# A change to a kernel

A Trainium2 kernel in raw Bass. Each change is traced through the code before it is run; then its result is given, and at the end why.

## The inputs

From the reference program:

~~~python
kernel_name = 'mk_early_fusion_d1_tok_img256_r4_eae486'
~~~

The reference program's inputs, by name, type and shape:

~~~text
x: float32 [32, 1, 64, 64]
txt: float32 [32, 128, 64]
L0_tok_weight: float32 [1600, 64]
L0_tok_bias: float32 [64]
L0_attn_Wq: float32 [64, 64]
L0_attn_Wk: float32 [64, 64]
L0_attn_Wv: float32 [64, 64]
L0_ffn_hl_w: float32 [4, 16, 64]
L0_ffn_hl_b: float32 [4, 16]
L0_ffn_wq: float32 [4, 4, 16, 16]
L0_ffn_wk: float32 [4, 16, 16]
L0_ffn_wv: float32 [4, 16, 16]
L0_ffn_gate_w: float32 [4, 4, 64]
L0_ffn_gate_b: float32 [4, 4]
L0_ffn_ln_g: float32 [16]
L0_ffn_ln_b: float32 [16]
L0_ffn_fc1_w: float32 [16, 16]
L0_ffn_fc1_b: float32 [16]
L0_ffn_fc2_w: float32 [16, 16]
L0_ffn_fc2_b: float32 [16]
L0_ffn_fnorm_g: float32 [16]
L0_ffn_fnorm_b: float32 [16]
L0_ffn_fgate_w: float32 [4, 64]
~~~

## The kernel

This version passes the check below. Parts that the changes do not touch are left out, as marked.

~~~python
import numpy as np
from contextlib import ExitStack
import concourse.bass as bass
from concourse import mybir
F32 = mybir.dt.float32
BF16 = mybir.dt.bfloat16
ALU = mybir.AluOpType
ACT = mybir.ActivationFunctionType
AX = mybir.AxisListType.X
B = 32
NTOK = 4
NTXT = 128
S = NTOK + NTXT
D = 64
NH, NE, HD = 4, 4, 16
HP = 32
PH, PW, STEP = 64, 25, 12
PW2 = (PW + 1) // 2
P = 128
MAIN = 128
TAIL = S - MAIN
DUO = 2
# ... lines 23 to 25 left out
NMASK = P + 2 * NE * P + S + DUO * TAIL
TILES = B + 1
ARENA = 14080
BUFS = 3
STACKS = 4
# ... lines 31 to 36 left out
HALF = QCOLS // 2
PCOLS = HALF + S
# ... lines 39 to 45 stand in the diff
CA = {}
C128 = {}
C64 = {}
def _columns(table, *parts):
    at = 0
    for name, n in parts:
        table[name] = (at, at + n)
        at += n
# ... lines 54 to 62 stand in the diff
CB = 8
CHUNKS = B // CB
# ... lines 65 to 82 stand in the diff
    def at(self, g, name):
        return g * len(self.order) + (self.order.index(name) + 1)
# ... lines 85 to 87 left out
V1 = Marks("sum inv gs g2 mix half mixed y")
V5 = Marks("z y2")
# ... lines 90 to 95 left out
    def at(self, name):
        return self.order.index(name) + 1
# ... lines 98 to 101 left out
class Chain:
    def __init__(self, eng, sem, base=0):
        self.eng, self.sem, self.base, self.n = eng, sem, base, 0
    def mark(self, ins):
        ins.then_inc(self.sem, 1)
        self.n += 1
# ... lines 108 to 114 stand in the diff
            return ctx.enter_context(nc.sbuf_tensor(name, shape, dt))
        def sem(name):
            return ctx.enter_context(nc.semaphore(name))
        arena = sb("arena", [P, ARENA])
        class Carve:
            def __init__(self, store, size):
                self.store, self.size, self.at = store, size, 0
            def take(self, rows, *shape):
# ... lines 123 to 128 left out
                    return a
                return a.rearrange("p (%s) -> p %s" % (" ".join(names), " ".join(names)), **dict(zip(names[1:], shape[1:])))
# ... lines 131 to 137 stand in the diff
            return k128[0:rows, a:b]
        def w(name):
            a, b = C64[name]
            return k64[:, a:b]
# ... lines 142 to 144 left out
        ident = ca_("ident")
# ... lines 146 to 229 left out
        sx_t = sb("sx_t", [P, B, TAIL])
        nz_t = sb("nz_t", [P, B, TAIL])
        u_tail = sb("u_tail", [P, NE, B, TAIL])
# ... lines 233 to 239 stand in the diff
        pT = late2.take(P, NH, NE * P)
        u_sb = late2.take(P, QCOLS)
        late = Carve(arena, ARENA)
# ... lines 243 to 256 stand in the diff
                self.lg = then(P, n, NE * NH)
                self.gm = then(P, n, NH)
                self.ginv = then(P, n, NH)
                self.g2 = then(P, n * NE * NH)
                self.om = then(P, n * NE, D)
                self.omh = then(P, n, 2, D)
                self.mixed = then(P, n, D)
                self.y = then(P, n, D)
                self.ysq = then(P, n, D)
                self.yn = then(P, n, D)
# ... lines 267 to 274 stand in the diff
                self.hp = then(P, n * NH, NH)
                self.hg = then(P, n, NH)
                self.hm = then(P, n)
                self.hinv = then(P, n)
        below = Carve(arena, B * D)
# ... lines 280 to 301 stand in the diff
        s_k64 = sem("s_k64")
        s_mk = sem("s_mk")
# ... lines 304 to 307 left out
        s_late = sem("s_late")
# ... lines 309 to 348 left out
        s_w2c = sem("s_w2c")
# ... lines 350 to 357 left out
        s_resid = sem("s_resid")
# ... lines 359 to 384 left out
        s_oc = sem("s_oc")
# ... lines 386 to 389 left out
        s_v1 = sem("s_v1")
# ... lines 391 to 395 left out
        s_fxT = sem("s_fxT")
        s_fc1 = sem("s_fc1")
# ... lines 398 to 403 stand in the diff
        s_csq2 = sem("s_csq2")
        s_cvar2 = sem("s_cvar2")
# ... lines 406 to 409 left out
        s_v8 = sem("s_v8")
        s_c_out = sem("s_c_out")
# ... lines 412 to 426 stand in the diff
            return v.rearrange("p (k j r) -> p k j r", j=DUO, r=DROWS)
        def duo_at(s):
# ... lines 429 to 436 left out
        def _(sp):
            sp.dma_start(xs2[0:PH], x.rearrange("b c r w -> r (b c) w")).then_inc(s_x_in, 16)
            for q in range(CHUNKS):
                rows = slice(q * CB, (q + 1) * CB)
                sp.dma_start(text[:, rows, :], txt[rows, :, :].rearrange("b t d -> t b d")).then_inc(s_txt[q], 16)
            def send_h1(i):
                if i == 0:
                    sp.wait_ge(s_h1, GROUPS)
                cols = slice(i * GB, (i + 1) * GB)
                sp.dma_start(h1c[NTOK:P, cols, :], h1t[0:P - NTOK, cols, :]).then_inc(s_h1_in, 16)
            def send_part(b, part, ready):
                p = b % BUFS
                sp.wait_ge(ready, b + 1)
                for i in range(PAIRS):
                    rows = slice(i * HD, (i + 1) * HD)
                    if Q_PART[i] == part:
                        sp.dma_start(qstack[b % STACKS][rows], parts[p][:, part, 0:HALF]).then_inc(stack_in[b % STACKS], 16)
                    if K_PART[i] == part:
                        sp.dma_start(kstack[b % STACKS][rows], parts[p][0:P:2, part, HALF:PCOLS]).then_inc(stack_in[b % STACKS], 16)
            def send_high(b):
                if b >= STACKS:
                    sp.wait_ge(s_p2, NH * (b - STACKS + 1))
# ... lines 459 to 462 left out
            def send_m(b):
                p = b % BUFS
                sp.wait_ge(s_mev, b + 1)
# ... lines 466 to 473 stand in the diff
                    first = min(first, B - 1)
                    sp.dma_start(out[first:first + n, 0:MAIN, :].rearrange("b t d -> t b d"), res[:, 0:n, :]).then_inc(s_c_out, 16)
            for b in range(BUFS):
                send_high(b)
                send_rest(b)
            def step_b(s):
                if BUFS <= s + 2 < B:
# ... lines 481 to 490 stand in the diff
            for s in range(LAST_STEP + 1):
                step_b(s)
            for part in DRAIN:
                if part is not None and part[1] == 8:
                    send_out(part[0])
            sp.wait_ge(s_c_out, 16 * (CGROUPS + 1))
        @block.gpsimd
        def _(pool):
            pool.dma_start(tokw_sb[:], tokw).then_inc(s_w_in, 16)
# ... lines 500 to 570 left out
            def c_affine(g):
# ... lines 572 to 575 left out
                pool.tensor_tensor(u.fo_g, u.fo, c("fn_g").unsqueeze(1).broadcast_to([P, u.n, D]), ALU.mult).then_inc(s_fo, 1)
                pool.wait_ge(s_fo, 2 * g + 1)
                pool.tensor_tensor(u.fo_b, u.fo_g, c("fn_b").unsqueeze(1).broadcast_to([P, u.n, D]), ALU.add).then_inc(s_fo, 1)
            def send_token(i):
                if i == 0:
                    pool.wait_ge(s_h1, GROUPS)
                    pool.wait_ge(s_kv, KV.at("h1"))
                if i < TAIL:
                    pool.dma_start(h1c[i:P:TAIL, B, :], h1t[P - NTOK + i:P - NTOK + i + 1]).then_inc(s_h1_tok, 16)
                else:
                    n = i - TAIL
                    pool.dma_start(h1c[n:n + 1, 0:B, :], h1k[n:P:NTOK, :]).then_inc(s_h1_tok, 16)
            def own_ends(p):
# ... lines 589 to 591 left out
                pool.tensor_tensor(pt_end[:], pt_row[:, MAIN:S].unsqueeze(1).broadcast_to([P, DUO, TAIL]),
                                   whose.rearrange("p (j t) -> p j t", j=DUO), ALU.mult).then_inc(s_end, 1)
            def step_b(s):
                if duo_at(s) is not None:
# ... lines 596 to 603 stand in the diff
                if BUFS <= s + 2 < B:
                    low(s + 2)
                g = c_at(s, 2)
# ... lines 607 to 634 left out
        def _(act):
# ... lines 636 to 649 left out
            def exps(g):
                for odd in range(2):
# ... lines 652 to 655 left out
                    for k in range(PAIRS_G):
                        act.activation(probs[g % 2][:, 2 * k + odd, :], banks[2 * (g % 2) + odd][:, k * S:(k + 1) * S], ACT.Exp,
                                       bias=nmax[g % 2][:, 2 * odd + k:2 * odd + k + 1]).then_inc(s_e, 1)
# ... lines 659 to 677 left out
            def sx_out(g):
                act.wait_ge(s_hl, g + 1)
                act.activation(sx_of(g * GB, GB).rearrange("p (k o t) -> p o k t", o=2, t=S)[:, :, :, NTOK:S],
                               banks[5][:, :].rearrange("p (o k t) -> p o k t", o=2, t=P), ACT.Identity,
                               bias=c("hl_b")).then_inc(s_hlc, 1)
# ... lines 683 to 705 left out
            def tok_sx():
                act.wait_ge(s_kp, KP.at("hl"))
                act.wait_ge(s_cst, 16 * N_CST)
                act.activation(sxT[:].rearrange("p (b t) -> p b t", t=S)[:, :, 0:NTOK],
                               banks[6][:, 0:P].rearrange("p (b n) -> p b n", n=NTOK), ACT.Identity,
                               bias=c("hl_b")).then_inc(s_ka, 1)
            def high(b):
                act.wait_ge(s_proj, b + 1)
                if b >= BUFS:
                    act.wait_ge(stack_in[(b - BUFS) % STACKS], 16 * SENDS * rounds(b - BUFS))
                act.activation(parts[b % BUFS][:, 0, :], proj_bank(b)[:, 0:PCOLS], ACT.Copy).then_inc(s_high, 1)
            def mid(b):
                act.wait_ge(s_rest, b + 1)
                act.activation(parts[b % BUFS][:, 1, :], rest[:], ACT.Copy).then_inc(s_mid, 1)
            act.wait_ge(s_k64, 16)
            act.activation(warm[:, 0:1], w("tok_b"), ACT.Gelu)
            for c_ in range(CHUNKS):
                square1(c_)
# ... lines 724 to 730 stand in the diff
            tok_out()
# ... lines 732 to 738 left out
            for s in range(STEPS):
                if s == 5:
                    act.wait_ge(s_cst, 16 * N_CST)
# ... lines 742 to 771 left out
            def tail_probs(p):
# ... lines 773 to 776 left out
                act.activation(ptT4[:], banks[7][0:DUO * TAIL, S + P:S + 2 * P], ACT.Copy).then_inc(s_ttc, 1)
            def m_out(b):
                act.wait_ge(s_mT, b + 1)
                if b > 0:
                    act.wait_ge(m_in[(b - 1) % STACKS], 16 * rounds(b - 1))
# ... lines 782 to 787 left out
            def values_out(b):
                act.wait_ge(s_val, b + 1)
                if b >= BUFS:
                    act.wait_ge(s_ut, (b - BUFS) // DUO + 1)
                ins = act.activation(va[b % BUFS][:, :, 0:HD], banks[6][:, 0:D].rearrange("t (n d) -> t n d", n=NH), ACT.Copy)
                if b % DUO == 1:
                    ins = act.activation(va_t[b // DUO % 2][:, :, 0:HD],
                                         banks[6][0:DUO * TAIL, D:2 * D].rearrange("t (n d) -> t n d", n=NH), ACT.Copy)
                ins.then_inc(s_vals, 1)
# ... lines 797 to 803 stand in the diff
                u = unit(g)
                act.wait_ge(s_v0, V0.at(g, "sub"))
                act.activation(u.lg, u.lg, ACT.Exp).then_inc(s_gexp, 1)
            def c_square1(g):
                u = unit(g)
                act.wait_ge(s_v1, V1.at(g, "y"))
                if reused(g):
                    act.wait_ge(s_cvar1, g)
                act.activation(u.ysq, u.y, ACT.Square, scale=float(HD) ** -0.5).then_inc(s_csq1, 1)
            def c_fxT(g):
                u = unit(g)
# ... lines 815 to 833 stand in the diff
                act.activation(u.ysq2, b5[:, :, 0:D], ACT.Square, scale=float(HD) ** -0.5).then_inc(s_csq2, 1)
            def c_hexp(g):
                u = unit(g)
                act.wait_ge(s_v7, V7.at(g, "sub"))
                act.activation(u.hg, u.hg, ACT.Exp).then_inc(s_hexp, 1)
            def c_part(s, k, do):
                g = c_at(s, k)
                if g is not None:
                    do(g)
            def step_b(s):
# ... lines 844 to 849 stand in the diff
                    high(s + 2)
                if p is not None:
# ... lines 852 to 862 left out
                    values_out(s)
# ... lines 864 to 875 stand in the diff
                elif k == 1:
                    c_square1(g)
                elif k == 3:
                    c_fxT(g)
# ... lines 880 to 885 stand in the diff
            def split_tails():
# ... lines 887 to 900 left out
        def _(dve):
            dve.memset(gmat2[:], 0.0).then_inc(s_late, 1)
            for p in range(BUFS):
                dve.memset(va[p][:], 1.0).then_inc(s_late, 1)
            for p in range(2):
                dve.memset(va_t[p][:], 1.0).then_inc(s_late, 1)
            for p in range(STACKS):
                dve.memset(kstack[p][ROWS:ROWS + PARTS, :, :], -1.0).then_inc(s_late, 1)
            dve.wait_ge(s_gm, 1)
# ... lines 910 to 919 stand in the diff
                return v.unsqueeze(2).broadcast_to([P, n, D])
            def center1(c_):
# ... lines 922 to 924 left out
                src = text[:, CB * c_:CB * (c_ + 1), :]
                a = ch.mark(dve.tensor_reduce(nsum1[:], src, axis=AX, op=ALU.add, negate=True))
                ch.need(a)
                dve.scalar_tensor_tensor(xn1[c_], spread(nsum1[:], CB), 1.0 / D, src, ALU.mult, ALU.add).then_inc(s_xc1, 1)
# ... lines 929 to 933 left out
            def scale1(c_):
                dve.wait_ge(s_rs1, c_ + 1)
                dve.tensor_tensor(xn1[c_], xn1[c_], spread(rstd1[c_ % 2][:], CB), ALU.mult).then_inc(s_xn1, 1)
            def v_out(c_, bank):
                dve.wait_ge(s_v, c_ + 1)
                dve.tensor_scalar(v_all[:, CB * c_:CB * (c_ + 1), 0:D], bank[:, :].rearrange("p (b d) -> p b d", d=D),
                                  float(D) ** -0.5, None, ALU.mult).then_inc(s_vc, 1)
# ... lines 941 to 956 left out
            def center2(g):
# ... lines 958 to 960 left out
                src = h1t[:, GB * g:GB * (g + 1), :]
# ... lines 962 to 1033 left out
            def take_rest(b):
# ... lines 1035 to 1037 left out
                dve.tensor_tensor(rest[:], proj_bank(b)[:, 0:PCOLS], parts[b % BUFS][:, 0, :], ALU.subtract).then_inc(s_rest, 1)
            def consts():
                dve.wait_ge(s_mk, 16)
                dve.tensor_copy(masks_sb[:], masks_f).then_inc(s_late, 1)
# ... lines 1042 to 1047 stand in the diff
                dve.tensor_copy(sx_rep[:], tails[:, 0:NH, :].unsqueeze(2).broadcast_to([P, NH, B, TAIL])).then_inc(s_rep, 1)
            center1(0)
# ... lines 1050 to 1131 left out
            def mask_tail(p):
# ... lines 1133 to 1135 left out
                two = slice(p * DUO, (p + 1) * DUO)
                dve.tensor_tensor(u_tail[:, :, two, :].rearrange("p e j t -> p j e t"),
                                  banks[7][:, S + 2 * P:S + 2 * P + DUO * DROWS].rearrange("p (j e t) -> p j e t", j=DUO, e=NE),
                                  nz_t[:, two, :].unsqueeze(2).broadcast_to([P, DUO, NE, TAIL]), ALU.mult).then_inc(s_utc, 1)
# ... lines 1140 to 1149 left out
            def c_gates1(g):
                u = unit(g)
# ... lines 1152 to 1158 stand in the diff
                need("rden")
                dve.tensor_tensor(u.pl.rearrange("p a (e n) -> p a e n", e=NE), o[:, :, D + NH:OC].rearrange("p a (e n) -> p a e n", e=NE),
                                  u.rden.unsqueeze(2).broadcast_to([P, u.n * NE, NE, NH]), ALU.mult).then_inc(s_v0, 1)
# ... lines 1162 to 1171 left out
            def c_mix(g):
                u = unit(g)
                def need(name):
                    dve.wait_ge(s_v1, V1.at(g, name))
                l4 = u.lg.rearrange("p t (e n) -> p t e n", e=NE)
                dve.wait_ge(s_gexp, g + 1)
                dve.tensor_reduce(u.gm, by_head(u.lg), axis=AX, op=ALU.add).then_inc(s_v1, 1)
                need("sum")
                dve.reciprocal(u.ginv, u.gm).then_inc(s_v1, 1)
                need("inv")
                dve.tensor_tensor(l4, l4, gates(u, u.ginv), ALU.mult).then_inc(s_v1, 1)
                need("gs")
                dve.tensor_tensor(u.g2, u.lg.rearrange("p t f -> p (t f)"), u.rden.rearrange("p a n -> p (a n)"), ALU.mult).then_inc(s_v1, 1)
                need("g2")
                dve.tensor_tensor(u.om.rearrange("p a (n d) -> p a n d", n=NH),
                                  tiles_of(g).rearrange("p t e f -> p (t e) f")[:, :, 0:D].rearrange("p a (n d) -> p a n d", n=NH),
                                  u.g2.rearrange("p (a n) -> p a n", n=NH).unsqueeze(3).broadcast_to([P, u.n * NE, NH, HD]),
                                  ALU.mult).then_inc(s_v1, 1)
                need("mix")
                o4 = u.om.rearrange("p (t e) d -> p t e d", e=NE)
                dve.tensor_tensor(u.omh, o4[:, :, 0:2], o4[:, :, 2:4], ALU.add).then_inc(s_v1, 1)
                need("half")
                dve.tensor_tensor(u.mixed, u.omh[:, :, 0], u.omh[:, :, 1], ALU.add).then_inc(s_v1, 1)
                need("mixed")
# ... lines 1196 to 1202 stand in the diff
            def spread(u, rs):
                return rs.unsqueeze(2).broadcast_to([P, u.n * NH, HD])
# ... lines 1205 to 1210 left out
            def c_norm1(g):
                u = unit(g)
                dve.wait_ge(s_crs1, 2 * g + 2)
                if reused(g):
                    dve.wait_ge(s_turn1, g)
                dve.tensor_tensor(u.yn.rearrange(heads, n=NH), u.y.rearrange(heads, n=NH), spread(u, u.rs_1), ALU.mult).then_inc(s_cyn1, 1)
# ... lines 1217 to 1232 stand in the diff
                u = unit(g)
                dve.wait_ge(s_csq2, g + 1)
# ... lines 1235 to 1237 left out
            def c_head_gates(g):
# ... lines 1239 to 1246 left out
                dve.tensor_tensor(u.hp.rearrange("p (t n) m -> p t n m", n=NH), u.yh[:, :, D:YC].rearrange("p t (n m) -> p t n m", n=NH),
                                  rs.rearrange("p (t n) m -> p t n m", n=NH), ALU.mult).then_inc(s_v7, 1)
# ... lines 1249 to 1278 left out
            def c_part(s, k, do):
                g = c_at(s, k)
                if g is not None:
                    do(g)
            def step_b(s):
# ... lines 1284 to 1304 left out
                if duo_at(s + 1) is not None:
                    tail_max(duo_at(s + 1))
# ... lines 1307 to 1322 stand in the diff
                    mask_out(B - 1)
                else:
                    drain(*part)
        @block.tensor
# ... lines 1327 to 1334 stand in the diff
            for i in range(PW2):
                mm = pe.matmul(banks[7][0:D, 0:P], tokw_sb[:, i, :], xs2[:, :, 2 * i:2 * i + STEP * (NTOK - 1) + 1:STEP],
# ... lines 1337 to 1344 left out
            def make_z(c_, bank):
                pe.wait_ge(s_txc, c_ + 1)
                pe.matmul(bank[:, :], gmat2[:], xnT[:, 4 * c_:4 * c_ + 4, 0:P], start=True, stop=True).then_inc(s_z, 1)
# ... lines 1348 to 1435 left out
            def tok_turned():
                pe.wait_ge(s_ka, KA.at("gelu"))
                pe.transpose(banks[7][:, P:P + D], tokT[:], ident[0:D, 0:D]).then_inc(s_kp, 1)
            def tok_keys():
                pe.wait_ge(s_kv, KV.at("xn"))
                pe.transpose(banks[7][:, 2 * P:3 * P], k_xn[:].rearrange("p o d -> p (o d)"), ident).then_inc(s_kp, 1)
            def tok_z():
                pe.wait_ge(s_kv, KV.at("xTt"))
                pe.matmul(banks[7][:, 3 * P:3 * P + D], gmat2[:], xnT[:, :, P:S], start=True, stop=True)
                pe.matmul(banks[7][:, 3 * P + D:4 * P], k_xnT[:], w("wv"), start=True, stop=True).then_inc(s_kp, 1)
            def tok_v():
                pe.wait_ge(s_zc, 2)
                for g in range(GROUPS):
                    n = NTOK * GB
# ... lines 1450 to 1456 stand in the diff
            turn_tokens(2, banks[2])
            turn_tokens(3, banks[3])
# ... lines 1459 to 1470 left out
            for s in range(STEPS):
# ... lines 1472 to 1490 left out
                if s == 5:
                    pe.wait_ge(s_kv, KV.at("xn2"))
                    pe.transpose(banks[6][0:D, 0:P], k_xn2[:], ident).then_inc(s_kp, 1)
                if s == 6:
# ... lines 1495 to 1501 stand in the diff
                if s == 10:
# ... lines 1503 to 1518 left out
            def pass1(b, k):
# ... lines 1520 to 1526 left out
                bank = banks[k % 2]
                blocks = range(NH * NE // 2) if k == 0 else range((k - 1) * NE, k * NE)
                first, keys = (0, LH) if k == 0 else (MAIN, MAIN)
# ... lines 1530 to 1539 left out
            def pass2(b, n):
# ... lines 1541 to 1547 left out
                bank = banks[2 + n % 2]
# ... lines 1549 to 1554 left out
            def weigh_b(b):
                pe.wait_ge(s_ex, NH * (b + 1))
                pe.wait_ge(s_vals, b + 1)
                if b > 0:
                    pe.wait_ge(s_oc, b)
                for n in range(NH):
                    mm = pe.matmul(banks[4][HP * n:HP * (n + 1), :], va[b % BUFS][:, n, :], pT[:, n, :], start=True, stop=True)
                mm.then_inc(s_av, 1)
            def turn_out(i):
# ... lines 1564 to 1568 left out
                bank = banks[0] if i == TAIL_TILE else banks[4]
                for e in range(NE):
                    src = u_sb[:, (e // 2) * HALF + e % 2:(e // 2 + 1) * HALF:2] if i != TAIL_TILE else u_tail[:, e].rearrange("p b t -> p (b t)")
                    mm = pe.matmul(bank[:, e * OC:(e + 1) * OC], src, c("wo")[:, e * OC:(e + 1) * OC], start=True, stop=True)
                mm.then_inc(s_tT, 1)
            def tail_scores(b):
# ... lines 1575 to 1583 left out
                for n in range(NH):
                    rows = slice(HP * n, HP * (n + 1))
# ... lines 1586 to 1614 left out
            def c_turn1(g, s):
# ... lines 1616 to 1623 stand in the diff
                pe.wait_ge(s_fxT, g + 1)
# ... lines 1625 to 1642 stand in the diff
                    c_turn1(g, B + 1)
# ... lines 1644 to 1651 stand in the diff
                if g is not None:
                    do(g, s)
            def before(s, k, sem_, n=1):
                g = c_at(s - 1, k)
                if g is not None:
                    pe.wait_ge(sem_, n * (g + 1))
            def step_b(s):
# ... lines 1659 to 1682 left out
                if s < B:
# ... lines 1684 to 1692 stand in the diff
                if 0 <= s - 1 < B - 1:
                    tail_scores(s - 1)
# ... lines 1695 to 1700 stand in the diff
                c_part(s, 5, c_center2)
            pe.wait_ge(s_rest, BUFS)
            pass1(0, 0)
            pe.wait_ge(s_resid, 2)
            pass1(0, 1)
            pass1(0, 2)
            pe.wait_ge(s_hlc, GROUPS)
            project_tails()
            for s in range(LAST_STEP + 1):
# ... lines 1710 to 1716 stand in the diff
def laid_out(i):
    f = np.float32
    h = {n: np.asarray(v) for n, v in i.items()}
    c128 = np.zeros((P, N128), f)
    ca = np.zeros((P, NA), f)
    c64 = np.zeros((D, N64), f)
    def at(name, table=C128, dst=c128):
        a, b = table[name]
        return dst[:, a:b]
    at("ident", CA, ca)[:] = np.eye(P, dtype=f)
    at("same", CA, ca)[:] = np.kron(np.eye(B, dtype=f), np.ones((NTOK, NTOK), f))
    masks = np.zeros((P, NMASK), f)
    tmask = masks[:, P + 2 * NE * P:]
    wq = at("wq").reshape(P, NE // 2, P)
    wq_t = at("wq_t").reshape(P, NE, D)
# ... lines 1732 to 1739 stand in the diff
        at("hl_b")[r, 0] = h["L0_ffn_hl_b"][n]
        at("hl_b")[HP * n + HD, 0] = 1.0
        at("hl_even", CA, ca)[0:D, r] = h["L0_ffn_hl_w"][n].T
        at("hl_odd", CA, ca)[D:P, r] = h["L0_ffn_hl_w"][n].T
        for e in range(NE):
# ... lines 1745 to 1754 left out
            for e2 in range(NE):
                wo[r, e, D + NH + e2 * NH + n] = h["L0_ffn_gate_w"][n, e2, e * HD:(e + 1) * HD]
                wo[HP * n + HD, 0, D + NH + e2 * NH + n] = h["L0_ffn_gate_b"][n, e2]
# ... lines 1758 to 1772 stand in the diff
    at("wv", C64, c64)[:] = h["L0_attn_Wv"].T
# ... lines 1774 to 1783 left out
    rows = masks[:, P:P + NE * P].reshape(P, NE, MAIN)[:, :, LH:]
    cols = masks[:, P + NE * P:P + 2 * NE * P].reshape(P, NE // 2, 2, LH, 2)
    for k in range(P):
        rows[k, :, k // 2 + 1:] = BIG
# ... lines 1788 to 1794 stand in the diff
    nc = bacc.Bacc("TRN2", target_bir_lowering=False, num_devices=1)
# ... lines 1796 to 1803 left out
~~~

## The check

Each version is built for the chip and then run in the instruction-level simulator with its race detector on. The run must end, and the outputs must be finite and agree with the reference within bounds. A version can fail by a data race, a semaphore race, a deadlock, NaN or inf, wrong values, a read of memory that it has not written, or a refusal by the build. The simulator fills memory that was never written with NaN and refuses most reads of bytes that still belong to an earlier tile.

## Change 1, to the kernel above

~~~diff
--- before.py
+++ after.py
@@ -39,7 +39,7 @@
 SENDS = 2 * PAIRS
 LH = MAIN // 2
 P1 = 3
-RING = 9
+RING = 8
 OC = D + NH + NE * NH
 YC = D + NH * NH
 BIG = -3e38
@@ -54,9 +54,10 @@
     return at
 NA = _columns(CA, ("ident", P), ("same", P), ("wv2", P), ("hl_even", P), ("hl_odd", P))
 N128 = _columns(C128, ("hl_b", 1), ("wq", NE // 2 * P), ("wq_t", NE * D), ("wk", P), ("wv", D),
-                ("sel", NH * D), ("wo", NE * OC), ("fn_g", D), ("fn_b", D))
-N64 = _columns(C64, ("wv", D), ("aq", P), ("ak", D), ("fc1", D), ("fg", NH), ("fg_of", NH * NH), ("center", D), ("fnb_all", P),
-               ("fc1_b", 1), ("tok_b", 1), ("ln_g", 1), ("ln_b", 1), ("fn_g", 1))
+                ("sel", NH * D), ("wo", NE * OC), ("fn_g", D), ("fn_b", D), ("fc1", P), ("fc2", P), ("w2", 2 * (D + NH * NH)),
+                ("fc1_b", 1), ("fc2_b", 1), ("ln_g", 1), ("ln_b", 1))
+N64 = _columns(C64, ("wv", D), ("aq", P), ("ak", D), ("fg", NH), ("fg_of", NH * NH), ("center", P), ("fnb_all", P),
+               ("tok_b", 1), ("fn_g", 1))
 GB = 4
 GROUPS = B // GB
 PAIRS_G = GB // 2
@@ -65,18 +66,21 @@
 VC = D + 1
 ZSTEP = HP + 2 * NTOK
 PSTEP = HP + NTOK
-GT = 3
-CGROUPS = 12
-STEADY = 10
+GT = 4
+STEADY = 7
+SIZES = (GT,) * STEADY + (2, 2, 1)
+CGROUPS = len(SIZES)
+FIRST = tuple(sum(SIZES[:g]) for g in range(CGROUPS))
 TAIL_TILE = B - 1
+TAIL_GROUP = CGROUPS - 2
 C_SLOTS = 9
 def slot_step(g, k):
-    return GT * g + GT + 1 + k
+    return FIRST[g] + SIZES[g] + 1 + k
 LAST_STEP = B
 LAST_DUO = DUOS - 1
-DRAIN = ((7, 8), (8, 5), (9, 2), (10, 0), None, (8, 6), (9, 3), (10, 1), (11, 0), (8, 7), (9, 4), (10, 2), (11, 1),
-         (8, 8), (9, 5), (10, 3), (11, 2), (9, 6), (10, 4), (11, 3), (9, 7), (10, 5), (11, 4), (9, 8), (10, 6), (11, 5),
-         (10, 7), (11, 6), (10, 8), (11, 7), (11, 8))
+DRAIN = ((7, 2), (8, 0), None, (5, 8), (6, 4), (7, 3), (8, 1), (9, 0), (6, 5), (7, 4), (8, 2), (9, 1), (6, 6), (7, 5),
+         (8, 3), (9, 2), (6, 7), (7, 6), (8, 4), (9, 3), (6, 8), (7, 7), (8, 5), (9, 4), (7, 8), (8, 6), (9, 5), (8, 7),
+         (9, 6), (8, 8), (9, 7), (9, 8))
 class Marks:
     def __init__(self, order):
         self.order = order.split()
@@ -108,7 +112,7 @@
         return self.n
     def need(self, n):
         self.eng.wait_ge(self.sem, self.base + n)
-def fusion_kernel(nc, x, txt, tokw, ca, c128, c64, fc2, masks, out, dbg=None):
+def fusion_kernel(nc, x, txt, tokw, ca, c128, c64, masks, out, dbg=None):
     ctx = ExitStack()
     with ctx:
         def sb(name, shape, dt=F32):
@@ -131,7 +135,6 @@
         kA = sb("kA", [P, NA])
         k128 = sb("k128", [P, N128])
         k64 = sb("k64", [D, N64])
-        fc2_sb = sb("fc2_sb", [D + 1, D])
         masks_sb = sb("masks_sb", [P, NMASK], BF16)
         def c(name, rows=P):
             a, b = C128[name]
@@ -233,7 +236,7 @@
         sx_rep = sb("sx_rep", [P, NH, B, TAIL])
         resid = sb("resid", [P, 2, D])
         h1c = sb("h1c", [P, TILES, D])
-        w2 = sb("w2", [D, YC])
+        gate2 = sb("gate2", [P, NH * NH])
         fg_g = sb("fg_g", [D, NH * NH])
         hgb = sb("hgb", [P, NH])
         late2 = Carve(o_flat, 10240)
@@ -243,14 +246,17 @@
         class Unit:
             def __init__(self, first, then, n):
                 self.n = n
-                self.y2T = first(D, n * P)
+                self.rows = P if n > 1 else D
+                self.blocks = max(1, n // 2)
+                rows, wide = self.rows, self.blocks * P
+                self.y2T = first(rows, wide)
                 self.yh = first(P, n, YC)
                 self.ysq2 = first(P, n, D)
                 self.fo = first(P, n, D)
                 self.fo_g = first(P, n, D)
                 self.fo_b = first(P, n, D)
                 self.fo_h = first(P, n, D)
-                self.res = first(P, n, D)
+                self.res = then(P, n, D)
                 self.rden = then(P, n * NE, NH)
                 self.pl = then(P, n * NE, NE * NH)
                 self.lgh = then(P, n, 2, NE * NH)
@@ -267,8 +273,9 @@
                 self.var_1 = then(P, n * NH)
                 self.eps_1 = then(P, n * NH)
                 self.rs_1 = then(P, n * NH)
-                self.fxT = then(D, n * P)
-                self.hT = then(D + 1, n * P)
+                self.fxT = then(rows, wide)
+                self.hT = then(rows, wide)
+                self.zT = then(rows, wide)
                 self.var_2 = then(P, n * NH)
                 self.eps_2 = then(P, n * NH)
                 self.rs_2 = then(P, n * NH)
@@ -280,22 +287,11 @@
         late.take(P, B * D)
         o_ring = late.take(P, RING, NE, OC)
         steady = Unit(below.take, late.take, GT)
-        two = Unit(late2.take, late2.take, 2)
-        one = Unit(late2.take, late2.take, 1)
+        ends = [Unit(room.take, room.take, n) for n, room in zip(SIZES[STEADY:], (late2, late2, late))]
         def unit(g):
-            return steady if g < STEADY else (two, one)[g - STEADY]
-        def first_of(g):
-            return GT * min(g, STEADY) + 2 * (g > STEADY)
+            return steady if g < STEADY else ends[g - STEADY]
         def reused(g):
             return 0 < g < STEADY
-        def turned_bank(g):
-            return (banks[6], banks[2], banks[3])[max(0, g - STEADY + 1)]
-        def center_bank(g):
-            return (banks[5], banks[1], banks[7])[max(0, g - STEADY + 1)]
-        def h1_of(g):
-            if g < STEADY:
-                return h1c[:, GT * g:GT * (g + 1), :]
-            return h1c[:, B - 2:B + 1:2, :] if g == STEADY else h1c[:, B - 1:B, :]
         banks = [ctx.enter_context(nc.psum_tensor(f"bank{i}", [P, 512], F32)) for i in range(8)]
         s_cst = sem("s_cst")
         s_ca = sem("s_ca")
@@ -398,6 +394,7 @@
         s_relu = sem("s_relu")
         s_hid = sem("s_hid")
         s_fc2 = sem("s_fc2")
+        s_biased = sem("s_biased")
         s_v5 = sem("s_v5")
         s_c2 = sem("s_c2")
         s_yh = sem("s_yh")
@@ -412,15 +409,33 @@
         stack_in = [sem(f"s_stack_in{i}") for i in range(STACKS)]
         m_in = [sem(f"s_m_in{i}") for i in range(STACKS)]
         block = ctx.enter_context(nc.Block())
-        N_CST = 2
+        N_CST = 1
         N_H1 = GROUPS
         STEPS = GROUPS + 5
         def c_at(s, k):
-            g, left = divmod(s - slot_step(0, k), GT)
-            return g if left == 0 and 0 <= g < STEADY and s <= LAST_STEP else None
+            if s > LAST_STEP:
+                return None
+            found = [g for g in range(CGROUPS - 2) if slot_step(g, k) == s]
+            return found[0] if found else None
+        def of(g, loop_bank, at, wide):
+            bank = banks[loop_bank] if g < STEADY else banks[1 + g - STEADY]
+            at = 0 if g < STEADY else at
+            return bank[0:unit(g).rows, at:at + wide]
+        def at_turn(g):
+            return of(g, 6, 0, unit(g).blocks * P)
+        def at_hidden(g):
+            return of(g, 5, P, unit(g).blocks * P)
+        def at_second(g):
+            return of(g, 6, 2 * P, unit(g).blocks * P)
+        def at_centre(g):
+            return (banks[5] if g < STEADY else banks[1 + g - STEADY])[:, 0:unit(g).n * YC]
+        def h1_of(g):
+            if g < TAIL_GROUP:
+                return h1c[:, FIRST[g]:FIRST[g] + SIZES[g], :]
+            return h1c[:, B - 2:B + 1:2, :] if g == TAIL_GROUP else h1c[:, B - 1:B, :]
         def tiles_of(g):
-            at = first_of(g) % RING
-            return o_ring[:, at:at + unit(g).n]
+            at = FIRST[g] % RING
+            return o_ring[:, at:at + SIZES[g]]
         def duos(v):
             return v.rearrange("p (k j r) -> p k j r", j=DUO + 1, r=DROWS)[:, :, 0:DUO + 1:DUO, :]
         def by_duo(v):
@@ -466,8 +481,8 @@
                 sp.dma_start(qstack[b % STACKS][ROWS:ROWS + PARTS], mpartsT[:]).then_inc(m_in[b % STACKS], 16)
             def send_out(g):
                 sp.wait_ge(s_v8, V8.at(g, "res"))
-                first, n, res = first_of(g), unit(g).n, unit(g).res
-                if g == STEADY:
+                first, n, res = FIRST[g], SIZES[g], unit(g).res
+                if g == TAIL_GROUP:
                     sp.dma_start(out[first:first + 1, 0:MAIN, :].rearrange("b t d -> t b d"), res[:, 0:1, :]).then_inc(s_c_out, 16)
                     sp.dma_start(out[:, MAIN:S, :], res[:, 1, :]).then_inc(s_c_out, 16)
                 else:
@@ -481,10 +496,10 @@
                     send_high(s + 2)
                 if s < B:
                     send_m(s)
+                if s < GROUPS:
+                    send_h1(s)
                 if BUFS <= s + 2 < B:
                     send_rest(s + 2)
-                if 1 <= s <= GROUPS:
-                    send_h1(s - 1)
                 g = c_at(s, 8)
                 if g is not None:
                     send_out(g)
@@ -596,8 +611,9 @@
                     own_ends(duo_at(s))
                 if s < B:
                     nonzero(s)
-                if 1 <= s <= TAIL + NTOK:
+                if 1 <= s <= TAIL:
                     send_token(s - 1)
+                    send_token(TAIL + s - 1)
                 g = c_at(s, 7)
                 if g is not None:
                     c_affine(g)
@@ -724,7 +740,6 @@
             tok_gelu()
             act.dma_start(k128[:], c128).then_inc(s_cst, 16)
             act.dma_start(masks_f, masks).then_inc(s_mk, 16)
-            act.dma_start(fc2_sb[:], fc2).then_inc(s_cst, 16)
             act.activation(warm[:, 1:2], w("tok_b"), ACT.Exp)
             turned(0, banks[0])
             turned(1, banks[1])
@@ -797,7 +812,7 @@
             def tile_out(i):
                 act.wait_ge(s_tT, i + 1)
                 if i >= RING:
-                    act.wait_ge(s_v1, V1.at(i // GT - RING // GT, "mix"))
+                    act.wait_ge(s_v1, V1.at((i - RING) // GT, "mix"))
                 bank = banks[0] if i == TAIL_TILE else banks[4]
                 act.activation(o_ring[:, i % RING], bank[:, 0:NE * OC].rearrange("p (e f) -> p e f", e=NE), ACT.Copy).then_inc(s_oc, 1)
             def c_gexp(g):
@@ -815,19 +830,25 @@
                 act.wait_ge(s_turn1, g + 1)
                 if reused(g):
                     act.wait_ge(s_v5, V5.at(g - 1, "y2"))
-                act.activation(u.fxT, turned_bank(g)[0:D, 0:u.n * P], ACT.Identity, bias=w("ln_b"), scale=w("ln_g")).then_inc(s_fxT, 1)
+                act.activation(u.fxT, at_turn(g), ACT.Identity, bias=c("ln_b", u.rows), scale=c("ln_g", u.rows)).then_inc(s_fxT, 1)
             def c_relu(g):
                 u = unit(g)
                 act.wait_ge(s_fc1, g + 1)
                 if reused(g):
                     act.wait_ge(s_fc2, g)
-                act.activation(u.hT[0:D], center_bank(g)[0:D, 0:u.n * P], ACT.Relu, bias=w("fc1_b")).then_inc(s_relu, 1)
+                act.activation(u.hT, at_hidden(g), ACT.Relu, bias=c("fc1_b", u.rows)).then_inc(s_relu, 1)
+            def c_biased(g):
+                u = unit(g)
+                act.wait_ge(s_fc2, g + 1)
+                if reused(g):
+                    act.wait_ge(s_v5, V5.at(g - 1, "z"))
+                act.activation(u.zT, at_second(g), ACT.Identity, bias=c("fc2_b", u.rows)).then_inc(s_biased, 1)
             def c_yh(g):
                 u = unit(g)
                 act.wait_ge(s_c2, g + 1)
                 if reused(g):
                     act.wait_ge(s_v7, V7.at(g - 1, "yn"))
-                b5 = center_bank(g)[:, 0:u.n * YC].rearrange("p (t f) -> p t f", t=u.n)
+                b5 = at_centre(g).rearrange("p (t f) -> p t f", t=u.n)
                 act.activation(u.yh, b5, ACT.Copy).then_inc(s_yh, 1)
                 if reused(g):
                     act.wait_ge(s_cvar2, g)
@@ -844,6 +865,7 @@
                 p = duo_at(s)
                 if p is not None:
                     exp_tail(p)
+                c_part(s - 1, 4, c_biased)
                 c_part(s - 1, 5, c_yh)
                 c_part(s - 1, 3, c_relu)
                 if BUFS <= s + 2 < B:
@@ -864,12 +886,12 @@
                 if 0 <= s - 1 < B:
                     exp_main(s - 1, 2)
                     exp_main(s - 1, 3)
-                if s == B:
-                    tile_out(TAIL_TILE)
                 c_part(s, 0, c_gexp)
                 c_part(s, 1, c_square1)
                 c_part(s, 3, c_fxT)
                 c_part(s, 7, c_hexp)
+                if s == B:
+                    tile_out(TAIL_TILE)
             def drain(g, k):
                 if k == 0:
                     c_gexp(g)
@@ -880,6 +902,7 @@
                 elif k == 4:
                     c_relu(g)
                 elif k == 5:
+                    c_biased(g)
                     c_yh(g)
                 elif k == 7:
                     c_hexp(g)
@@ -910,10 +933,9 @@
             dve.wait_ge(s_late, 1)
             for h in range(2):
                 dve.tensor_copy(gmat2[h * D:(h + 1) * D, h * D:(h + 1) * D], banks[6][h * D:(h + 1) * D, 0:D]).then_inc(s_gmc, 1)
-            dve.tensor_copy(w2[:, 0:D], w("center")).then_inc(s_w2c, 1)
             dve.tensor_scalar(fg_g[:], w("fg_of"), w("fn_g"), None, ALU.mult).then_inc(s_w2c, 1)
             dve.wait_ge(s_w2, 1)
-            dve.tensor_copy(w2[:, D:YC], banks[5][0:D, 0:NH * NH]).then_inc(s_w2c, 1)
+            dve.tensor_copy(gate2[:], banks[5][:, 0:NH * NH]).then_inc(s_w2c, 1)
             dve.tensor_copy(hgb[:], banks[5][:, NH * NH:NH * NH + NH]).then_inc(s_w2c, 1)
             ch = Chain(dve, s_dve_a)
             def spread(v, n):
@@ -1042,6 +1064,9 @@
                 dve.wait_ge(s_cst, 16 * N_CST)
                 dve.tensor_scalar(c("wq"), c("wq"), float(HD) ** 0.5, None, ALU.mult).then_inc(s_late, 1)
                 dve.tensor_scalar(c("wq_t"), c("wq_t"), float(HD) ** 0.5, None, ALU.mult).then_inc(s_late, 1)
+                for h in range(2):
+                    rows = slice(h * D, (h + 1) * D)
+                    dve.tensor_copy(c("w2")[rows, h * YC + D:(h + 1) * YC], gate2[rows, :]).then_inc(s_late, 1)
             def first_tails():
                 tails = sxT[:].rearrange("p (b t) -> p b t", b=B)[:, :, MAIN:S]
                 dve.wait_ge(s_hlc, 1)
@@ -1152,7 +1177,7 @@
                 def need(name):
                     dve.wait_ge(s_v0, V0.at(g, name))
                 o = tiles_of(g).rearrange("p t e f -> p (t e) f")
-                dve.wait_ge(s_oc, first_of(g) + u.n)
+                dve.wait_ge(s_oc, FIRST[g] + u.n)
                 if reused(g):
                     dve.wait_ge(s_v1, V1.at(g - 1, "y"))
                 dve.reciprocal(u.rden, o[:, :, D:D + NH]).then_inc(s_v0, 1)
@@ -1196,7 +1221,7 @@
                 if reused(g):
                     dve.wait_ge(s_cyn1, g)
                 dve.wait_ge(s_resid, 2)
-                n = u.n - (g == STEADY)
+                n = u.n - (g == TAIL_GROUP)
                 if n < u.n:
                     dve.tensor_tensor(u.y[:, n], u.mixed[:, n], resid[:, 1], ALU.add)
                 dve.tensor_tensor(u.y[:, 0:n], u.mixed[:, 0:n], resid[:, 0:1].broadcast_to([P, n, D]), ALU.add).then_inc(s_v1, 1)
@@ -1217,16 +1242,16 @@
             def c_hidden(g):
                 u = unit(g)
                 dve.wait_ge(s_relu, g + 1)
-                dve.scalar_tensor_tensor(u.hT[0:D], u.fxT, 0.0, u.hT[0:D], ALU.not_equal, ALU.mult).then_inc(s_hid, 1)
+                dve.scalar_tensor_tensor(u.hT, u.fxT, 0.0, u.hT, ALU.not_equal, ALU.mult).then_inc(s_hid, 1)
             def c_second(g):
                 u = unit(g)
-                dve.wait_ge(s_fc2, g + 1)
+                dve.wait_ge(s_biased, g + 1)
                 if g == 0:
                     dve.wait_ge(s_h1_in, 16 * N_H1)
                     dve.wait_ge(s_h1_tok, 16 * (TAIL + NTOK))
-                else:
+                elif reused(g):
                     dve.wait_ge(s_c2, g)
-                dve.scalar_tensor_tensor(u.y2T, u.fxT, 0.0, turned_bank(g)[0:D, 0:u.n * P], ALU.not_equal, ALU.mult).then_inc(s_v5, 1)
+                dve.scalar_tensor_tensor(u.y2T, u.fxT, 0.0, u.zT, ALU.not_equal, ALU.mult).then_inc(s_v5, 1)
                 dve.wait_ge(s_v5, V5.at(g, "z"))
                 dve.tensor_tensor(u.y2T, u.y2T, u.fxT, ALU.add).then_inc(s_v5, 1)
             def c_var2(g):
@@ -1307,16 +1332,12 @@
                 c_part(s, 0, c_gates1)
             def drain(g, k):
                 (c_gates1, c_mix, c_var1, c_norm1, c_hidden, c_second, c_var2, c_head_gates, c_result)[k](g)
-            dve.memset(steady.hT[D:D + 1, :], 1.0).then_inc(s_resid, 1)
             for k in range(P1):
                 row_max(0, k)
             split_max(0)
             dve.wait_ge(s_tsplit, M4.at(0, "high"))
             dve.tensor_tensor(by_duo(trest[:]), by_duo(banks[3][0:D, :]), duos(tparts[:, 0, :]), ALU.subtract).then_inc(s_tsplit, 1)
             for s in range(LAST_STEP + 1):
-                if s == B - 2:
-                    dve.memset(two.hT[D:D + 1, :], 1.0).then_inc(s_resid, 1)
-                    dve.memset(one.hT[D:D + 1, :], 1.0).then_inc(s_resid, 1)
                 step_b(s)
             for part in DRAIN:
                 if part is None:
@@ -1327,8 +1348,8 @@
         def _(pe):
             pe.wait_ge(s_k64, 16)
             pe.matmul(banks[6][:, 0:D], w("aq"), w("ak"), start=True, stop=True).then_inc(s_gm, 1)
-            pe.wait_ge(s_w2c, 2)
-            pe.matmul(banks[5][0:D, 0:NH * NH], w("center"), fg_g[:], start=True, stop=True)
+            pe.wait_ge(s_w2c, 1)
+            pe.matmul(banks[5][:, 0:NH * NH], w("center"), fg_g[:], start=True, stop=True)
             pe.matmul(banks[5][:, NH * NH:NH * NH + NH], w("fnb_all"), w("fg"), start=True, stop=True).then_inc(s_w2, 1)
             pe.wait_ge(s_x_in, 32)
             pe.wait_ge(s_w_in, 16)
@@ -1450,7 +1471,7 @@
                     mm = pe.matmul(banks[6][0:n, g * D:(g + 1) * D], k_xnT[:, g * n:(g + 1) * n], w("wv"), start=True, stop=True)
                 mm.then_inc(s_kp, 1)
             pe.wait_ge(s_gmc, 2)
-            pe.wait_ge(s_w2c, 4)
+            pe.wait_ge(s_w2c, 3)
             turn_tokens(0, banks[0])
             turn_tokens(1, banks[1])
             tok_turned()
@@ -1495,7 +1516,7 @@
                     pe.wait_ge(s_ka, KA.at("turn2c"))
                     pe.matmul(banks[6][:, 0:P], ca_("hl_even")[0:D, :], k_xn2T[:], start=True, stop=True).then_inc(s_kp, 1)
                 if s == 7:
-                    pe.wait_ge(s_late, 4 + BUFS + 2 + STACKS)
+                    pe.wait_ge(s_late, 6 + BUFS + 2 + STACKS)
                     pe.wait_ge(s_ka, KA.at("sx"))
                 if s in (7, 8, 9):
                     project(s - 7)
@@ -1616,8 +1637,8 @@
                 u = unit(g)
                 pe.wait_ge(s_cyn1, g + 1)
                 bank6_free(s)
-                for t in range(u.n):
-                    mm = pe.transpose(turned_bank(g)[0:D, t * P:(t + 1) * P], u.yn[:, t, :], ident)
+                for j in range(u.blocks):
+                    mm = pe.transpose(at_turn(g)[:, j * P:(j + 1) * P], u.yn[:, 2 * j:min(u.n, 2 * j + 2), :].rearrange("p t d -> p (t d)"), ident)
                 mm.then_inc(s_turn1, 1)
             def c_first(g, s):
                 u = unit(g)
@@ -1625,18 +1646,20 @@
                 pe.wait_ge(s_rest, min(s + 2, B))
                 if reused(g):
                     pe.wait_ge(s_csq2, g)
-                pe.matmul(center_bank(g)[0:D, 0:u.n * P], w("fc1"), u.fxT, start=True, stop=True).then_inc(s_fc1, 1)
+                pe.matmul(at_hidden(g), c("fc1", u.rows)[:, 0:u.rows], u.fxT, start=True, stop=True).then_inc(s_fc1, 1)
             def c_second(g, s):
                 u = unit(g)
                 pe.wait_ge(s_hid, g + 1)
                 bank6_free(s)
-                pe.matmul(turned_bank(g)[0:D, 0:u.n * P], fc2_sb[:], u.hT, start=True, stop=True).then_inc(s_fc2, 1)
+                pe.matmul(at_second(g), c("fc2", u.rows)[:, 0:u.rows], u.hT, start=True, stop=True).then_inc(s_fc2, 1)
             def c_center2(g, s):
                 u = unit(g)
                 pe.wait_ge(s_v5, V5.at(g, "y2"))
                 bank5_free(s)
-                for t in range(u.n):
-                    mm = pe.matmul(center_bank(g)[:, t * YC:(t + 1) * YC], u.y2T[:, t * P:(t + 1) * P], w2[:], start=True, stop=True)
+                wide = min(2, u.n) * YC
+                for j in range(u.blocks):
+                    mm = pe.matmul(at_centre(g)[:, j * wide:(j + 1) * wide], u.y2T[:, j * P:(j + 1) * P], c("w2", u.rows)[:, 0:wide],
+                                   start=True, stop=True)
                 mm.then_inc(s_c2, 1)
             def drain(g, k):
                 if k == 3:
@@ -1644,8 +1667,7 @@
                 elif k == 4:
                     c_first(g, B + 1)
                 elif k == 5:
-                    if slot_step(g, 4) > LAST_STEP:
-                        c_second(g, B + 1)
+                    c_second(g, B + 1)
                     c_center2(g, B + 1)
             def c_part(s, k, do):
                 g = c_at(s, k)
@@ -1684,9 +1706,7 @@
                     turn_max(s)
                 if s < B:
                     before(s, 3, s_fxT)
-                    g = c_at(s - 1, 4)
-                    if g is not None:
-                        pe.wait_ge(s_v5, V5.at(g, "z"))
+                    before(s, 4, s_biased)
                     project_values(s)
                 if 0 <= s - 1 < B:
                     pass2(s - 1, 2)
@@ -1695,6 +1715,7 @@
                 if 0 <= s - 1 < B:
                     pass2(s - 1, 3)
                 if s == B:
+                    weigh_b(B - 1)
                     turn_out(TAIL_TILE)
                 c_part(s, 3, c_turn1)
                 c_part(s, 4, c_second)
@@ -1710,7 +1731,6 @@
                 step_b(s)
             for part in DRAIN:
                 if part is None:
-                    weigh_b(B - 1)
                     turn_out(B)
                 else:
                     drain(*part)
@@ -1732,8 +1752,7 @@
     wk, wv = at("wk"), at("wv")
     sel = at("sel").reshape(P, NH, D)
     wo = at("wo").reshape(P, NE, OC)
-    fc1 = at("fc1", C64, c64)
-    fc2 = np.zeros((D + 1, D), f)
+    fc1, fc2, w2 = at("fc1"), at("fc2"), at("w2")
     center = np.eye(HD, dtype=f) - f(1.0 / HD)
     for n in range(NH):
         r, k = slice(HP * n, HP * n + HD), slice(HD * n, HD * (n + 1))
@@ -1758,15 +1777,18 @@
         wk[r, 2 * n::2 * NH] = h["L0_ffn_wk"][n].T
         wv[r, k] = h["L0_ffn_wv"][n].T
         sel[r, n, k] = center
-        at("center", C64, c64)[k, k] = center
+        for o in (0, D):
+            at("center", C64, c64)[k, o + HD * n:o + HD * (n + 1)] = center
         at("fg_of", C64, c64)[k, n * NH:(n + 1) * NH] = h["L0_ffn_fgate_w"][:, k].T
         at("fnb_all", C64, c64)[k, :] = h["L0_ffn_fnorm_b"][:, None]
-        fc1[k, k] = h["L0_ffn_fc1_w"].T
-        fc2[k, k] = h["L0_ffn_fc2_w"].T
-        fc2[D, k] = h["L0_ffn_fc2_b"]
-        at("fc1_b", C64, c64)[k, 0] = h["L0_ffn_fc1_b"]
-        for name, src in (("ln_g", "ln_g"), ("ln_b", "ln_b"), ("fn_g", "fnorm_g")):
-            at(name, C64, c64)[k, 0] = h["L0_ffn_" + src]
+        at("fn_g", C64, c64)[k, 0] = h["L0_ffn_fnorm_g"]
+        for o in range(2):
+            r, z = slice(o * D + HD * n, o * D + HD * (n + 1)), slice(o * YC + HD * n, o * YC + HD * (n + 1))
+            fc1[r, r] = h["L0_ffn_fc1_w"].T
+            fc2[r, r] = h["L0_ffn_fc2_w"].T
+            w2[r, z] = center
+            for name in ("fc1_b", "fc2_b", "ln_g", "ln_b"):
+                at(name)[r, 0] = h["L0_ffn_" + name]
         at("fn_g")[:, k] = h["L0_ffn_fnorm_g"]
         at("fn_b")[:, k] = h["L0_ffn_fnorm_b"]
     at("tok_b", C64, c64)[:, 0] = h["L0_tok_bias"]
@@ -1788,7 +1810,7 @@
         for high in range(2):
             cols[k, :, high, 0:max(0, k - high * LH)] = BIG
     return {"x": h["x"], "txt": h["txt"], "tokw": taps.reshape(P, PW2, D), "ca": ca, "c128": c128, "c64": c64,
-            "fc2": fc2, "masks": masks}
+            "masks": masks}
 def kernel(**inputs):
     import concourse.bacc as bacc
     from concourse.bass_utils import run_bass_kernel_spmd as run
~~~

### Trace

1. Hunks in order.
- `RING` 9→8. Tables: `fc1`, `fc2`, `w2` and biases move into `C128`; `center` becomes [64,128].
- `GT` 4, `STEADY` 7, `SIZES` with 2, 2, 1 ends, `TAIL_GROUP`, new `slot_step` and `DRAIN`.
- `fc2` argument and `fc2_sb` go; `w2` becomes `gate2`.
- `Unit`: pairs of tiles share 128 rows; `res` moves to `then`; `zT` is new; `ends` carved from `late2`, `late2`, `late`.
- `s_biased` new; `N_CST` 1; `c_at`, bank helpers, `h1_of`, `tiles_of`.
- SP and Pool: h1 sends move earlier.
- ACT: `c_biased`, moved `tile_out(TAIL_TILE)`. DVE: gate copies, `zT` operand, removed memsets.
- PE: new wait counts, paired transposes and matmuls, `weigh_b(B - 1)` moved to step 32. Host layout follows.

2. Groups. SIZES sum to 28+5 = 33 = `TILES`; FIRST = 0,4,…,24,28,30,32. Ring slots: group 7 at 28%8=4, slots 4-5; group 8 at 6-7; group 9 at 0. No slice wraps. `V1.at((i - RING) // GT, "mix")`: tile 8 waits for group 0 (tiles 0-3), tile 30 for group 5 (tile 22), tile 32 for group 6 (tile 24). The last o_ring reader is the `u.om` multiply that gives "mix". Group 6 mixes at step 30, before tile 32 in the drain. Closed.

3. Is each (g,k) issued exactly once? Slot starts are 4g+5 for the first seven and 31 for group 7. At step 32 run (7,1), (6,3), (5,7). DRAIN has (5,8), (6,4..8), (7,2..8), (8,0..8), (9,0..8), each k ascending in g. ACT's shifted calls: `c_part(s - 1, 3, c_relu)` would take group 6 at step 33, and drain k=4 does it. `c_biased` for group 5 runs at step 30; no group has slot 4 or 5 at step 32, so nothing is lost or doubled. PE's `c_second(g, B + 1)` without its condition sees groups 6-9, all with slot 4 above 32. Closed.

4. Arena in fp32 columns. `late`: 2048 + 8·4·84 = 4736. Steady `below`: 256+320+5·256 = 1856 of 2048; `res` there would give 2112, hence its move. Steady `then` sums to 4376, reaching 9112; `one` takes about 1814, reaching 10926 of 14080. `late2`: pT 2048, u_sb 512 (each e reads 128 of 256 interleaved columns), two units of 3116: 8792 of 10240. All fit. What once lived in arena columns between the old end, about 8354, and 10926 is in left-out lines; `one` is written only in the drain, and `zT` first at step 10.

5. PSUM layout. `of` gives steady groups offset 0 and 256 columns in banks 6 and 5; centre is 320. Ends use one bank each: turn 0:128, hidden 128:256, second 256:384, centre up to 160. Could centre overwrite unread turn or hidden data? PE waits `V5.at(g, "y2")`, which follows `s_biased`, `s_hid` and `s_fxT`, so ACT has finished. Every output stays in one 2 KiB bank, as the Trainium skill's PSUM page requires.

6. Are banks 1, 2, 3 free for the ends? Bank 1 held pass1 scores, banks 2 and 3 pass2. `weigh_b(B - 1)` at step 32 waits `s_ex` ≥ 128, after every exp of batch 31 has read banks 2 and 3; pass2 consumes the maxima taken from bank 1. Group 7's transpose follows in PE order. Closed by `pe.wait_ge(s_ex, NH * (b + 1))`.

7. Does the moved `weigh_b(31)` hang or overwrite? It also waits `s_oc` ≥ 31, tile 30 copied out of bank 4, and `s_vals` ≥ 32. ACT's `exp_main(31, 3)` and tile 30 stand before the late c_parts, and PE has issued pass2(31,3). ACT then runs c_square1(7), c_fxT(6), c_hexp(5), then tile_out(31); PE's c_turn1(6) comes after turn_out(31) but needs no copy of tile 31. DVE's (8,0) waits `s_oc` ≥ 32, given at the end of ACT step 32; mask_out(31) comes after, then turn_out(32). No cycle in the printed lines.

8. Bank 6 with `c_biased`. PE's next `project_values` waits `before(s, 4, s_biased)`. ACT does that c_biased in the same step, and it does not depend on this project_values. `c_biased` waits on PE's fc2 of the previous step. No cycle. `zT` reuse is closed by `V5.at(g - 1, "z")`; `y2T` by `s_c2`.

9. Constants and counts. Is N_CST right? One DMA now raises `s_cst`. `s_w2c`: fg_g 1, gate2 2, hgb 3; PE waits 1 and 3. `s_late`: gmat2, BUFS, 2, STACKS, masks, wq, wq_t, two w2 copies = 6+BUFS+2+STACKS, matching PE's wait; that wait also covers `fc1`, `fc2`, `w2` in k128.

10. gate2 is written by DVE and read by DVE in `consts`. The Trainium skill's VectorE page says its DRAIN alone does not make such a read safe. PE waits `s_w2c` ≥ 3 before all token turns, and DVE chunk work waits on results downstream of them (`v_out` on `s_v`). Where `consts` is called is left out; if it follows that work, the chain orders it.

11. Removed memsets. The hT row of ones is no longer read: fc2 has a bias through `c("fc2_b", u.rows)`. They also raised `s_resid`, while PE and DVE wait for 2. Do the resid writes alone give 2? `resid` is [P, 2, D], with separate main and tail parts, but its writers are left out. This stays open; PE's early wait would hang if they gave only 1.

12. Algebra. Transposing `yn[:, 2j:2j+2]` puts tile 2j on rows 0:64 and 2j+1 on 64:128; block-diagonal fc1 and fc2 keep them apart. w2 is 128×160 with centre at o·80 and gate columns at h·80+64, matching the copied rows of gate2 (both halves from the doubled `center`). For n=1 the top-left 64 rows and 80 columns serve. `scalar_tensor_tensor` has both inputs from partition 0, and biases are [rows,1]. Closed.

13. Sends. Pool steps 1..4 send i = 0..3 and 4..7: 8 = TAIL+NTOK. SP steps 0..7 send all GROUPS, and `send_h1(0)` still waits `s_h1`. DVE waits the full totals before it overwrites arena 0:2048. `h1_of(8)` takes columns 30 and 32, `h1_of(9)` column 31. Output DMAs: 10 groups + 1 = CGROUPS+1.

14. Forecast. No printed line fails. Riskiest new accesses are the end-group banks 1-3, closed by the `s_ex` wait in `weigh_b(B - 1)`, and `zT`, closed by `s_biased` and `V5` "z". Remaining doubt is in left-out lines: first the `s_resid` count (a hang), then the call place of `consts` and the arena overlay (a race). A pass is the likelier result.

Verdict before the run: it passes the check (chance of passing: 72 in 100).

### Result

The version passed the check.

## Why change 1 passed

A near version deadlocked:

~~~text
DeadlockException: Deadlock detected!
simulate(): machine quiescent with 39 timeline(s) still parked — deadlock:
  core 0 I-1066: parked on SemWait { wait: SyncWait { sync_type: semaphore, id: 211, ant_name: Some("s_v7"), wait_mode: sem_ge_imm, wait_value: Some(42), wait_reg: None }, receive_overhead_ns: 8 }
  core 0 I-2419: parked on SemWait { wait: SyncWait { sync_type: semaphore, id: 211, ant_name: Some("s_v7"), wait_mode: sem_ge_imm, wait_value: Some(41), wait_reg: None }, receive_overhead_ns: 8 }
[cut]
~~~

From that version to this one:

~~~diff
--- before.py
+++ after.py
@@ -79,7 +79,7 @@
 LAST_STEP = B
 LAST_DUO = DUOS - 1
-DRAIN = ((7, 2), (8, 0), None, (6, 4), (7, 3), (8, 1), (9, 0), (6, 5), (7, 4), (8, 2), (9, 1), (6, 6), (7, 5), (8, 3),
-         (9, 2), (6, 7), (7, 6), (8, 4), (9, 3), (6, 8), (7, 7), (8, 5), (9, 4), (7, 8), (8, 6), (9, 5), (8, 7), (9, 6),
-         (8, 8), (9, 7), (9, 8))
+DRAIN = ((7, 2), (8, 0), None, (5, 8), (6, 4), (7, 3), (8, 1), (9, 0), (6, 5), (7, 4), (8, 2), (9, 1), (6, 6), (7, 5),
+         (8, 3), (9, 2), (6, 7), (7, 6), (8, 4), (9, 3), (6, 8), (7, 7), (8, 5), (9, 4), (7, 8), (8, 6), (9, 5), (8, 7),
+         (9, 6), (8, 8), (9, 7), (9, 8))
 class Marks:
     def __init__(self, order):
~~~

The easiest place to break was the hand-written `DRAIN` list after the regrouping. `slot_step(g, k)` is `FIRST[g] + SIZES[g] + 1 + k`, so group 5 reaches stage 8 at 20+4+1+8 = 33. `LAST_STEP` is 32, and `c_at` returns None beyond it. Its stage 7 falls on step 32 and still runs in the loop; stage 8 must come from `DRAIN`. The entry `(5, 8)` supplies it.

The near version differs only in lacking that entry. DVE's `drain` then never calls `c_result(5)`, and SP never calls `send_out(5)`. The semaphores are cumulative: `at` gives `g * len(self.order)` plus a position, so one omitted stage leaves later thresholds out of reach. The message shows waits on `s_v7` for 41 and 42 parked. Likely these wait, through a stage in between, on increments that `c_result(5)` gives. The definition of V7 and the body of `c_result` are not printed, and the message does not name the instructions, so that pairing is likely, not certain.

The deciding rule comes from the code: each stage of each group must be issued once, by the loop or by `DRAIN`, because waits count totals.

On a chip. No chip run of this version is shown, and a pass in the simulator leaves that open.

The trace in hindsight. The forecast was right. Step 3 decided it: it placed (5,7) at step 32, listed (5,8) in `DRAIN`, and checked that each stage occurs once. Step 7 followed the late order of ACT, PE and DVE, partly through left-out lines. Step 11 left the `s_resid` count open, and step 10 the call place of `consts`, both on left-out lines; step 4 left earlier users of the arena columns open. The pass settles these for the simulator: the wait for 2 is met and no race was reported.

To carry over. When group sizes or the last loop step change in a kernel with a hand-written drain list, compute every group's step for every stage and check that each stage past the last step stands in the list once, since cumulative semaphore counts hang on an omitted one.
